# A change to a kernel

A Trainium2 kernel in raw Bass. Each change is traced through the code before it is run; then its result is given, and at the end why.

## The inputs

From the reference program:

~~~python
kernel_name = 'mk_xattn_ffn_d2_seqx_r8_1077e9'
~~~

The reference program's inputs, by name, type and shape:

~~~text
x: float32 [4, 256, 256]
ctx_2048: float32 [4, 1601, 256]
pos_BxS2: int32 [4, 1601]
itok_BxS_4096_4607: int32 [4, 256]
itok_BxS_0_1023: int32 [4, 256]
L0_xattn_Wq: float32 [2048, 256]
L0_xattn_Wk: float32 [512, 256]
L0_xattn_Wv: float32 [512, 256]
L0_xattn_Wo: float32 [256, 2048]
L0_xattn_q_norm_w: float32 [128]
L0_xattn_k_norm_w: float32 [128]
L0_ffn_gate_w: float32 [256, 32]
L0_ffn_w_gate: float32 [32, 256, 176]
L0_ffn_w_up: float32 [32, 256, 176]
L0_ffn_w_down: float32 [32, 176, 256]
L0_ffn_sw_gate: float32 [256, 352]
L0_ffn_sw_up: float32 [256, 352]
L0_ffn_sw_down: float32 [352, 256]
L1_xattn_W_kvc: float32 [256, 64]
L1_xattn_W_dq: float32 [256, 96]
L1_xattn_W_uq: float32 [96, 2048]
L1_xattn_W_qr: float32 [96, 1024]
L1_xattn_W_uk: float32 [64, 2048]
L1_xattn_W_kr: float32 [64, 64]
L1_xattn_W_uv: float32 [64, 2048]
L1_xattn_W_o: float32 [2048, 256]
L1_ffn_gate_w: float32 [256, 768]
L1_ffn_up_w: float32 [256, 768]
L1_ffn_down_w: float32 [768, 256]
L1_ffn_gate_scale: float32 [768]
L1_ffn_up_scale: float32 [768]
L1_ffn_down_scale: float32 [256]
~~~

## The kernel

This version passes the check below. Parts that the changes do not touch are left out, as marked.

~~~python
import concourse.bass as bass
from concourse import mybir
from contextlib import ExitStack
import numpy as np
F32 = mybir.dt.float32
BF16 = mybir.dt.bfloat16
I32 = mybir.dt.int32
U32 = mybir.dt.uint32
F16 = mybir.dt.float16
ALU = mybir.AluOpType
ACT = mybir.ActivationFunctionType
AX = mybir.AxisListType
P = 128
B, S, D = 4, 256, 256
# ... lines 15 to 18 left out
KVH, REP, HD = 4, 4, 128
NK = S + CTX
KT = -(-NK // P)
KP = KT * P
BANKS = [(k, min(512, NK - k)) for k in range(0, NK, 512)]
NB = len(BANKS)
PAIRS = (KT + 1) // 2
HALF = HD // 2
# ... lines 27 to 31 left out
TILES = 2 * REP
# ... lines 33 to 50 left out
QUANT_STEPS = 10
class Scope:
# ... lines 53 to 62 left out
    def sb(self, name, shape, dt=F32):
        return self.stack.enter_context(self.nc.sbuf_tensor(f"{self.name}_{name}", shape, dt))
    def ps(self, name, shape, dt=F32):
        return self.stack.enter_context(self.nc.psum_tensor(f"{self.name}_{name}", shape, dt))
    def sem(self, name):
        self.sems.append(self.nc.alloc_semaphore(name=f"{self.name}_{name}"))
        return self.sems[-1]
def wait(eng, sem, value):
    if not isinstance(value, int) or value > 0:
        eng.wait_ge(sem, value)
def prepare(nc, t, x):
    with Scope(nc, "prep") as sc:
# ... lines 75 to 77 left out
        ident = sc.sb("ident", [P, P])
# ... lines 79 to 94 left out
        turned = sc.sb("turned", [P, 2, 4, R1])
# ... lines 96 to 105 left out
        s = {n: sc.sem(n) for n in names}
        kv_in, kv_out, w_in, w_out, rows_out = ([sc.sem(f"{n}{i}") for i in range(2)] for n in ("kv_in", "kv_out", "w_in", "w_out", "rows_out"))
        WEIGHTS = [("wq_l", "wq_s", 4096), ("wkv_l", "wkv_s", 2048), ("wo_l", "wo_s", 4096)]
        with nc.Block() as block:
            @block.sync
            def _(sp):
                sp.dma_start(x[:, :, :], t["x_l"]).then_inc(s["x_in"], 16)
                for dst, src in ((ident, "ident_l"), (pos_i, "pos_l"), (invf, "invf_l")):
                    sp.dma_start(dst[:, :], t[src]).then_inc(s["small_in"], 16)
                sp.dma_start(kv32[:, 0, :, S:KP], t["ctx_l"][0]).then_inc(kv_in[0], 16)
                for dst, src in ((wcat[:, :, 0:KVC], "kvc_l"), (kvcT[:, :], "kvcT_l"), (wkr[:, :], "wkr_l"), (cos[:, :, :], "cosk_l"), (sin[:, :, :], "sink_l")):
                    sp.dma_start(dst, t[src]).then_inc(s["table_in"], 16)
                for i, (src, _, n) in enumerate(WEIGHTS[:2]):
                    sp.dma_start(w32[i][:, :], t[src]).then_inc(w_in[i], 16)
                    if i == 0:
                        sp.dma_start(kv32[:, 1, :, S:KP], t["ctx_l"][1]).then_inc(kv_in[1], 16)
# ... lines 122 to 125 left out
                for b in range(B):
# ... lines 127 to 129 left out
                    if b + 2 < B:
                        sp.wait_ge(s["k_done"], GROUPS_K * (b + 1))
                        sp.dma_start(kv32[:, b % 2, :, S:KP], t["ctx_l"][b + 2]).then_inc(kv_in[b % 2], 16)
# ... lines 133 to 154 left out
            def _(pe):
# ... lines 156 to 189 left out
            def _(act):
                def weight(i):
# ... lines 192 to 194 left out
                    nc.scalar.activation(whl[i % 2][:, 0, :], w32[i % 2][:, :], ACT.Copy).then_inc(s["w_hi"], 1)
                def weight_out(i):
                    _, dst, n = WEIGHTS[i]
# ... lines 198 to 202 left out
                def high(b):
                    for n in (2 * b, 2 * b + 1):
# ... lines 205 to 208 left out
                        nc.scalar.activation(kv32[:, b % 2, :, o:o + P], xT_ps[n % 2][:, :, :], ACT.Copy).then_inc(s["xT_used"], 1)
# ... lines 210 to 212 left out
                    for c in range(DC):
                        nc.scalar.activation(kvhl[:, b % 2, 0, c, :], kv32[:, b % 2, c, :], ACT.Copy).then_inc(s["kv_hi"], 1)
                def values(b):
                    wait(act, rows_out[b % 2], 32 * (b // 2))
                    for q in range(GROUPS_K):
                        m = min(4, CT - 4 * q)
                        act.wait_ge(s["k_done"], GROUPS_K * b + q + 1)
                        nc.scalar.activation(rows[:, b % 2, 4 * q:4 * q + m, 0:KVC], ps[(GROUPS_K * b + q) % 2][:, 0:m, 0:KVC],
                                             ACT.Copy).then_inc(s["k_values"], 1)
                def mean_row(b):
                    act.wait_ge(s["mean_done"], b + 1)
                    act.wait_ge(s["filled"], 5)
                    nc.scalar.activation(mean[:, b, 0:KVC], mean_ps[:, :], ACT.Copy, scale=1.0 / CTX).then_inc(s["mean_ready"], 1)
                high(0)
                act.wait_ge(s["wkr_done"], 1)
                nc.scalar.activation(wcat[:, :, KVC:ROW], w_ps[:, :, :], ACT.Copy).then_inc(s["wcat_ready"], 1)
# ... lines 229 to 243 left out
                nc.scalar.activation(cosines, cosines, ACT.Sin, bias=halfpi[:, 0:1], scale=-1.0).then_inc(s["trig_ready"], 1)
# ... lines 245 to 253 left out
            def _(pool):
# ... lines 255 to 262 left out
                def weight_low(i):
                    n = WEIGHTS[i][2]
                    pool.wait_ge(s["w_hi"], i + 1)
                    nc.gpsimd.tensor_tensor(whl[i % 2][:, 1, :], w32[i % 2][:, :], whl[i % 2][:, 0, :], ALU.subtract).then_inc(s["w_lo"], 1)
                for b in range(B):
                    pool.wait_ge(s["kv_hi"], DC * b + 2)
                    nc.gpsimd.tensor_tensor(kvhl[:, b % 2, 1, 1, :], kv32[:, b % 2, 1, :], kvhl[:, b % 2, 0, 1, :], ALU.subtract).then_inc(s["kv_lo1"], 1)
# ... lines 270 to 272 left out
            def _(dve):
# ... lines 274 to 283 left out
                for n in range(TT):
                    V.tensor_scalar(xh[:, n, :], x[:, n, :], mv[:, n, 0:1], mv[:, n, 1:2], ALU.subtract, ALU.mult).then_inc(s["xhat_ready"], 1)
# ... lines 286 to 290 left out
                def low(b):
                    dve.wait_ge(s["kv_hi"], DC * b + 1)
                    V.tensor_tensor(kvhl[:, b % 2, 1, 0, :], kv32[:, b % 2, 0, :], kvhl[:, b % 2, 0, 0, :], ALU.subtract).then_inc(s["kv_lo0"], 1)
# ... lines 294 to 309 left out
                turns, red = (trig[:, :, a, :, :].rearrange("p b k f -> p b (k f)") for a in (0, 1))
# ... lines 311 to 320 left out
                link(V.scalar_tensor_tensor(red, turns, -TURN[0], angle, ALU.mult, ALU.add))
                low(1)
                link(V.scalar_tensor_tensor(red, turns, -TURN[1], red, ALU.mult, ALU.add))
                rope(1)
                link(V.scalar_tensor_tensor(red, turns, -TURN[2], red, ALU.mult, ALU.add))
                link(V.tensor_scalar(red, red, PI_DOWN, -PI_DOWN, ALU.min, ALU.max))
                link(V.tensor_scalar(turns, red, -1.0, None, ALU.mult))
                V.tensor_tensor(turns, turns, red, ALU.max).then_inc(s["trig_reduced"], 1)
                low(2)
                rope(2)
                low(3)
# ... lines 332 to 348 stand in the diff
def tasks_of(place, prep, first, last):
    found = []
    for kind, n in place:
        if kind[-1] == "-":
            if not first:
                found.append((kind[:-1], n, -1))
        elif kind in ("AT", "WO"):
            if not last:
                found.append((kind, n, 0))
        elif prep:
            found.append((kind, n, 1))
    return found
def projected(i, prep):
    return [x for place in SLOTS[i - 1] for x in place if x[0] in ("KV", "Q")] if i and prep else []
def attend(nc, t, x, groups=GROUPS):
    with Scope(nc, "att") as sc:
        kvT = sc.sb("kvT", [P, 2, 2, DC, KP], BF16)
        tab = sc.sb("tab", [P, 2, 2, KT, HALF])
        wkv = sc.sb("wkv", [P, 2, 2, DC, 2 * HD], BF16)
        wq = sc.sb("wq", [P, 2, 2, DC, REP * HD], BF16)
        wo = sc.sb("wo", [P, 2, 2, REP, D], BF16)
        kw, qw, ident = sc.sb("kw", [P, HD]), sc.sb("qw", [P, HD]), sc.sb("ident", [P, P])
# ... lines 371 to 377 left out
        scaled, cosd, sind = (sc.sb(n, [P, REP, HD]) for n in ("scaled", "cosd", "sind"))
        rs = sc.sb("rs", [P, REP])
        rs_first = sc.sb("rs_first", [P, len(POOL_ORDER), REP])
        kp = sc.sb("kp", [P, 2 * PAIRS, HD])
        qp = sc.sb("qp", [P, 2, REP, HD])
        K = sc.sb("K", [P, 2, 2, KP], BF16)
        V = sc.sb("V", [P, 2, KT, 2, HD], BF16)
        Q = sc.sb("Q", [P, 2, 2, TILES, P], BF16)
        mx = sc.sb("mx", [P, 2, NB])
        negmax = sc.sb("negmax", [P, 4])
        es = sc.sb("es", [P, 4, NB])
        rsum, rinv = sc.sb("rsum", [P, 4]), sc.sb("rinv", [P, 4])
# ... lines 390 to 395 stand in the diff
        scores = sc.ps("scores", [P, NB * 512])
        pT_ps = [sc.ps(f"pT{i}", [P, 4, P]) for i in range(2)]
# ... lines 398 to 412 stand in the diff
            return min(2, KT - 2 * j)
        def quad(i):
            return min(4, KT - 4 * i)
        def each_group(eng, group, tail):
            group(0, 0, True, groups > 1)
            group(1, 1, False, groups > 2)
            if groups > 4:
                with eng.Fori(1, groups // 2 - 1) as p:
                    group(2 * p, 0, False, True)
                    group(2 * p + 1, 1, False, True)
            if groups > 2:
                group(groups - 2, 0, False, True)
                group(groups - 1, 1, False, False)
            tail(groups)
# ... lines 427 to 433 stand in the diff
                    for dst, src in ((wkv[:, par, :, :, :].rearrange("p a c n -> p (a c n)"), t["wkv_s"][h]),
                                     (kvT[:, par, :, :, :].rearrange("p a c k -> p (a c k)"), t["kv_s"][b])):
# ... lines 436 to 458 stand in the diff
                        bk, bn, bg = before.pop()
                        wait(pe, s[FREE[bk]], nth(bk, bn, bg))
                    before.append((kind, n, gt))
                    if kind == "KV":
                        if n == 0:
                            pe.wait_ge(load[par], 32 * (gt // 2 + 1))
                        for m in range(pair(n)):
                            o = aux[:, m * 256:(m + 1) * 256]
                            k0 = (2 * n + m) * P
                            for c in range(DC):
                                for a, w in ((0, 0), (0, 1), (1, 0)):
                                    last = nc.tensor.matmul(o, kvT[:, par, a, c, k0:k0 + P], wkv[:, par, w, c, :],
                                                            start=(c, a, w) == (0, 0, 0), stop=(c, a) == (DC - 1, 1))
                    elif kind == "Q":
                        if n == 0:
                            pe.wait_ge(wq_load[par], 16 * (gt // 2 + 1))
                        for c in range(DC):
# ... lines 476 to 497 stand in the diff
                                                        start=(m, a, w) == (0, 0, 0), stop=(m, a) == (REP - 1, 1))
# ... lines 499 to 509 stand in the diff
                                                    start=(a, w) == (0, 0), stop=a == 1)
                        last.then_inc(s["qk_done"], 1)
                def turn_probs(tile, i, j):
                    wait(pe, s["exp_done"], NB * tile + j + 1)
                    wait(pe, s["pt_lo"], NB * tile + j - 1)
                    for m in range(quad(j)):
                        k0 = (4 * j + m) * P
                        last = nc.tensor.transpose(pT_ps[j % 2][:, m, :], prob[:, i % 2, k0:k0 + P], ident[:, :])
                    last.then_inc(s["pt_done"], 1)
                def apply_values(tile, i, j, g, par):
                    if i == 0 and j == 0:
                        pe.wait_ge(s["v_lo"], nth("KV", PAIRS - 1, g))
                    if j == 0:
                        wait(pe, s["o_done"], tile)
                    pe.wait_ge(s["pt_lo"], NB * tile + j + 1)
                    for m in range(quad(j)):
                        k = 4 * j + m
                        for a, w in ((0, 0), (0, 1), (1, 0)):
                            last = nc.tensor.matmul(out_ps[:, i % 2, :], pT[:, i % 2, a, k, :], V[:, par, k, w, :],
                                                    start=(k, a, w) == (0, 0, 0), stop=(k, a) == (KT - 1, 1))
                    if j == NB - 1:
                        last.then_inc(s["pv_done"], 1)
                def slot(i, g, u, first, prep, last):
                    ahead, amid, behind = (tasks_of(place, prep, first, last) for place in SLOTS[i])
                    old = not (first and i == 0) and not (last and i > 0)
                    tile, oi = TILES * g + i - 1, (i - 1) % TILES
                    og, opar = (g, u) if i else (g - 1, 1 - u)
# ... lines 537 to 543 left out
                    if old:
                        apply_values(tile, oi, 0, og, opar)
                        turn_probs(tile, oi, 2)
                        apply_values(tile, oi, 1, og, opar)
                        turn_probs(tile, oi, 3)
                    for x_ in amid:
                        task(*x_, g, u)
                    if old:
                        apply_values(tile, oi, 2, og, opar)
                        apply_values(tile, oi, 3, og, opar)
                    for x_ in behind:
                        task(*x_, g, u)
# ... lines 556 to 562 stand in the diff
                    bk, bn, _ = before.pop()
# ... lines 564 to 580 stand in the diff
                def step(k):
                    eng.wait_ge(linked, base + k)
                if kind == "KV":
                    m, raw, weight, ss, out = pair(n), kvraw[:, n % 4, :, 0:HD], kw, kss[:, n % 4, :], kp[:, 2 * n:2 * n + pair(n), :]
                    cos, sin = (tab[:, par, a, 2 * n:2 * n + m, :] for a in range(2))
                    shape = [P, m, HALF]
                    eng.wait_ge(s["kvraw_ready"], nth("KV", n, g))
                else:
                    m, raw, weight, ss, out = REP, qraw[:, n, :, :], qw, qss[:, n, :], qp[:, n, :, :]
                    shape = [P, m, HALF]
                    cos, sin = (tab[:, par, a, n:n + 1, :].to_broadcast(shape) for a in range(2))
                    eng.wait_ge(s["qraw_ready"], nth("Q", n, g))
                a, b, c = scaled[:, 0:m, :], cosd[:, 0:m, :], sind[:, 0:m, :]
                eng.tensor_tensor(a, raw[:, 0:m, :], weight[:, :].unsqueeze(1).to_broadcast([P, m, HD]), ALU.mult).then_inc(linked, 1)
# ... lines 595 to 597 left out
                eng.tensor_tensor(c[:, :, 0:HALF], a[:, :, HALF:HD], sin, ALU.mult).then_inc(linked, 1)
                eng.tensor_tensor(c[:, :, HALF:HD], a[:, :, 0:HALF], sin, ALU.mult).then_inc(linked, 1)
                scale = rs_first[:, order, 0:m] if first else rs[:, 0:m]
                if not first:
                    eng.wait_ge(s["k_ss" if kind == "KV" else "q_ss"], nth(kind, n, g))
                    eng.tensor_tensor(scale, ss[:, 0:m], eps[:, 0 if kind == "KV" else 1, 0:m], ALU.add).then_inc(linked, 1)
                step(3)
                eng.tensor_tensor(b[:, :, 0:HALF], b[:, :, 0:HALF], c[:, :, 0:HALF], ALU.subtract).then_inc(linked, 1)
                if not first:
                    step(5)
                    eng.tensor_tensor(scale, scale, nhalf[:, 0:m], ALU.pow).then_inc(linked, 1)
                else:
                    step(4)
                    eng.wait_ge(s["norm_first"], 2 * order + 2)
# ... lines 612 to 620 stand in the diff
            def _(act):
                def task(kind, n, ahead, g, u):
                    gt = g + ahead
# ... lines 624 to 630 stand in the diff
                        wait(act, s["kp_done"], nth("KV", n, gt) - 4)
                        wait(act, s["v_lo"], nth("KV", n, gt) - 4)
                        nc.scalar.activation(kvraw[:, n % 4, 0:m, :], bank[:, 0:m, :], ACT.Copy).then_inc(s["kvraw_ready"], 1)
                    elif kind == "Q":
# ... lines 635 to 642 stand in the diff
                        if n == 0:
                            wait(act, s["pv_done"], TILES * (gt - 1))
                        act.wait_ge(s["kvraw_ready"], nth("KV", n, gt))
                        nc.scalar.activation(V[:, par, 2 * n:2 * n + m, 0, :], kvraw[:, n % 4, 0:m, HD:2 * HD], ACT.Copy).then_inc(s["vhi_ready"], 1)
                def probs_high(tile, i, j):
                    act.wait_ge(s["pt_done"], NB * tile + j + 1)
                    m = quad(j)
                    nc.scalar.activation(pT[:, i % 2, 0, 4 * j:4 * j + m, :], pT_ps[j % 2][:, 0:m, :], ACT.Copy).then_inc(s["pt_hi"], 1)
                def exponent(tile, i, k):
                    if k == 0:
                        act.wait_ge(s["negmax_ready"], tile + 1)
# ... lines 654 to 662 stand in the diff
                    tile, oi = TILES * g + i, (i - 1) % TILES
                    old = not (first and i == 0) and not (last and i > 0)
                    if old:
# ... lines 666 to 672 stand in the diff
                        task(*x_, g, u)
                    if old:
                        probs_high(tile - 1, oi, 2)
                    if not last:
                        exponent(tile, i, 0)
                    if old:
                        probs_high(tile - 1, oi, 3)
                    if not last:
# ... lines 681 to 695 left out
            def _(dve):
                def task(kind, n, ahead, g, u):
                    gt = g + ahead
                    par = (u + ahead) % 2
                    if kind in ("KV", "Q"):
                        return
                    if kind == "WO":
                        dve.wait_ge(s["wo_done"], nth("WO", n, gt))
                        tile = 2 * (gt // KVH) + n
# ... lines 705 to 713 stand in the diff
                        dve.wait_ge(s["kvraw_ready"], nth("KV", n, gt))
                        for q in range(m):
                            k_rows = kvraw[:, n % 4, q, 0:HD]
                            last = nc.vector.scalar_tensor_tensor(kjunk[:, n % 4, q, :], k_rows, 1.0 / HD, k_rows,
                                                                  ALU.mult, ALU.mult, accum_out=kss[:, n % 4, q:q + 1])
                        last.then_inc(s["k_ss"], 1)
                        dve.wait_ge(s["vhi_ready"], nth("KV", n, gt))
                        nc.vector.tensor_tensor(V[:, par, 2 * n:2 * n + m, 1, :], kvraw[:, n % 4, 0:m, HD:2 * HD], V[:, par, 2 * n:2 * n + m, 0, :],
                                                ALU.subtract).then_inc(s["v_lo"], 1)
                    elif kind == "Q":
                        dve.wait_ge(s["qraw_ready"], nth("Q", n, gt))
# ... lines 725 to 728 left out
                def row_max(tile, i):
                    for k, (lo, n) in enumerate(BANKS):
                        dve.wait_ge(s["qk_done"], NB * tile + k + 1)
                        nc.vector.reduce_max(mx[:, i % 2, k:k + 1], scores[:, lo:lo + n], AX.X).then_inc(s["bank_max"], 1)
                    dve.wait_ge(s["bank_max"], NB * tile + NB)
                    nc.vector.tensor_reduce(negmax[:, i % 4:i % 4 + 1], mx[:, i % 2, :], AX.X, ALU.max, negate=True).then_inc(s["negmax_ready"], 1)
                def row_sum(tile, i):
                    dve.wait_ge(s["exp_done"], NB * tile + NB)
                    nc.vector.reduce_sum(rsum[:, i % 4:i % 4 + 1], es[:, i % 4, :], AX.X).then_inc(s["sum_ready"], 1)
                    dve.wait_ge(s["sum_ready"], tile + 1)
                    nc.vector.reciprocal(rinv[:, i % 4:i % 4 + 1], rsum[:, i % 4:i % 4 + 1]).then_inc(s["rinv_ready"], 1)
                def probs_low(tile, i, j):
                    dve.wait_ge(s["pt_hi"], NB * tile + j + 1)
                    m = quad(j)
                    nc.vector.tensor_tensor(pT[:, i % 2, 1, 4 * j:4 * j + m, :], pT_ps[j % 2][:, 0:m, :], pT[:, i % 2, 0, 4 * j:4 * j + m, :],
                                            ALU.subtract).then_inc(s["pt_lo"], 1)
                def slot(i, g, u, first, prep, last):
                    ahead, amid, behind = (tasks_of(place, prep, first, last) for place in SLOTS[i])
                    tile, oi = TILES * g + i, (i - 1) % TILES
                    old = not (first and i == 0) and not (last and i > 0)
                    if old:
                        probs_low(tile - 1, oi, 0)
                        probs_low(tile - 1, oi, 1)
                    if not last:
                        row_max(tile, i)
                    for x_ in ahead:
                        task(*x_, g, u)
                    if old:
                        row_sum(tile - 1, oi)
                        probs_low(tile - 1, oi, 2)
                        probs_low(tile - 1, oi, 3)
                    for kind, n in projected(i, prep):
                        raw_rows(kind, n, g + 1, 1 - u)
                    for x_ in amid + behind:
                        task(*x_, g, u)
                dve.wait_ge(s["pad"], 4)
                dve.wait_ge(s["const"], 48)
                dve.wait_ge(s["seg_in"], 16)
                nc.vector.tensor_copy(segt[:, :], segt_i[:, :]).then_inc(s["row_ready"], 1)
# ... lines 768 to 770 left out
                for b in range(B):
                    tiles = slice(b * TT // B, (b + 1) * TT // B)
                    nc.vector.tensor_scalar(first_row[:, tiles], segt[:, tiles], float(b * TAB_ROWS), None, ALU.add).then_inc(s["row_ready"], 1)
# ... lines 774 to 782 left out
            def _(pool):
                def prep(g, par):
# ... lines 785 to 788 left out
                nc.gpsimd.memset(prob[:, :, NK:KP], 0.0).then_inc(s["pad"], 1)
                nc.gpsimd.memset(eps[:, 0, :], RMS_EPS).then_inc(s["pad"], 1)
                nc.gpsimd.memset(eps[:, 1, :], RMS_EPS * HD).then_inc(s["pad"], 1)
                pool.wait_ge(s["pad"], 4)
                pool.wait_ge(s["const"], 48)
                for order, (kind, n) in enumerate(POOL_ORDER):
                    ss, m = (kss[:, n % 4, :], pair(n)) if kind == "KV" else (qss[:, n, :], REP)
                    scale = rs_first[:, order, 0:m]
                    pool.wait_ge(s["k_ss" if kind == "KV" else "q_ss"], nth(kind, n, 0))
                    nc.gpsimd.tensor_tensor(scale, ss[:, 0:m], eps[:, 0 if kind == "KV" else 1, 0:m], ALU.add).then_inc(s["norm_first"], 1)
                    pool.wait_ge(s["norm_first"], 2 * order + 1)
                    nc.gpsimd.tensor_tensor(scale, scale, nhalf[:, 0:m], ALU.pow).then_inc(s["norm_first"], 1)
                pool.wait_ge(s["kp_done"], PAIRS)
                pool.wait_ge(s["qp_done"], 2)
# ... lines 803 to 838 left out
NCONST = CONST["zero"].stop
NCAST = CONST["upto"].stop
SPAN = 512
STEPS = TOK // SPAN
def normalize(nc, t, name, x, hhl, h32=None, loads=(), rows=None):
    with Scope(nc, name) as sc:
        xn = sc.sb("xn", [P, TT, D])
        stats, mv, nhalf, ident = sc.sb("stats", [P, TT, 6]), sc.sb("mv", [P, TT, 2]), sc.sb("nhalf", [P, TT]), sc.sb("ident", [P, P])
        ps = [sc.ps(f"t{i}", [P, DC, P]) for i in range(4)]
        names = ["ident_in", "half_set", "stat", "var_ready", "rstd_ready", "xn_ready", "t_done", "t_hi", "t_lo", "rows_out"]
        s = {n: sc.sem(n) for n in names}
        with nc.Block() as block:
            @block.sync
            def _(sp):
                sp.dma_start(ident[:, :], t["ident_l"]).then_inc(s["ident_in"], 16)
                for dst, src, loaded in loads:
                    sp.dma_start(dst, src).then_inc(loaded, 16)
# ... lines 856 to 860 left out
            def _(pool):
# ... lines 862 to 866 left out
            def _(pe):
# ... lines 868 to 875 left out
            def _(act):
                for n in range(TT):
                    act.wait_ge(s["t_done"], n + 1)
                    if h32 is not None:
                        nc.scalar.activation(h32[:, :, n * P:(n + 1) * P], ps[n % 4][:, :, :], ACT.Copy).then_inc(s["t_lo"], 1)
                        continue
                    nc.scalar.activation(hhl[:, 0, :, n * P:(n + 1) * P], ps[n % 4][:, :, :], ACT.Copy).then_inc(s["t_hi"], 1)
            @block.vector
            def _(dve):
# ... lines 885 to 892 left out
                for n in range(TT):
                    nc.vector.tensor_scalar(xn[:, n, :], x[:, n, :], mv[:, n, 0:1], mv[:, n, 1:2], ALU.subtract, ALU.mult).then_inc(s["xn_ready"], 1)
                for n in range(TT if h32 is None else 0):
                    dve.wait_ge(s["t_hi"], n + 1)
                    nc.vector.tensor_tensor(hhl[:, 1, :, n * P:(n + 1) * P], ps[n % 4][:, :, :], hhl[:, 0, :, n * P:(n + 1) * P],
                                            ALU.subtract).then_inc(s["t_lo"], 1)
def route(nc, t, x, h32, sel, selb, gates, wabs, wvo, loads):
    with Scope(nc, "route") as sc:
# ... lines 901 to 908 left out
        s = {n: sc.sem(n) for n in ["gw_in", "logits_done", "sig_ready", "step", "wide_in", "a_done", "a_used"]}
# ... lines 910 to 914 left out
        with nc.Block() as block:
            @block.tensor
            def _(pe):
# ... lines 918 to 933 left out
            def _(act):
                act.wait_ge(s["step"], 1)
                nc.scalar.activation(sig[:, :, :], logit[:, :, :], ACT.Sigmoid).then_inc(s["sig_ready"], 1)
                for i in range(2):
                    act.wait_ge(s["a_done"], i + 1)
                    nc.scalar.activation(wabs[:, 8 * i:8 * i + 8, :], a_ps[i][0:QC, :].rearrange("p (m k) -> p m k", m=8), ACT.Copy).then_inc(s["a_used"], 1)
                for h in range(H1):
                    act.wait_ge(s["a_done"], h + 3)
                    nc.scalar.activation(wvo[KVC * (h % 2):KVC * (h % 2) + KVC, h // 2, :], a_ps[(h + 2) % 4][0:KVC, 0:D], ACT.Copy).then_inc(s["a_used"], 1)
            @block.vector
            def _(dve):
# ... lines 945 to 987 left out
def experts(nc, t, x, wabs, wvo, wq):
    with Scope(nc, "moe") as sc:
# ... lines 990 to 992 left out
        const, cast, ones = sc.sb("const", [P, NCONST]), sc.sb("cast", [P, NCAST], BF16), sc.sb("ones", [P, P], BF16)
        ident = sc.sb("ident", [P, P])
# ... lines 995 to 1019 left out
        s = {n: sc.sem(n) for n in names}
        load, stored, gathered, back = ([sc.sem(f"{n}{i}") for i in range(r)] for n, r in (("load", WRING), ("stored", YRING), ("gathered", XRING), ("back", 2)))
# ... lines 1022 to 1038 left out
        with nc.Block() as block:
            @block.sync
            def _(sp):
                sp.wait_ge(s["const_in"], 16)
                sp.dma_start(t["xrow_s"][EMPTY:EMPTY + 1, :], const[0:1, CONST["zero"]]).then_inc(s["zero_out"], 16)
# ... lines 1044 to 1061 left out
            def _(pool):
# ... lines 1063 to 1082 left out
            def _(pe):
# ... lines 1084 to 1095 left out
                    nc.tensor.matmul(base_ps, tiles_of[:, :], cast[0:E_ALL, CONST["before"]], start=True, stop=True)
# ... lines 1097 to 1156 left out
            def _(act):
# ... lines 1158 to 1161 left out
                def rows_turned(i):
                    act.wait_ge(s["xt_done"], i + 1)
                    wait(act, s["up_done"], SHARED + i - 2)
                    nc.scalar.activation(xT[:, i % 3, :, :], xt_ps[i % 2][:, 0:DC * P].rearrange("p (c n) -> p c n", c=DC), ACT.Copy).then_inc(s["xt_sb"], 1)
                def result(i):
                    act.wait_ge(s["y_done"], SHARED + i + 1)
                    wait(act, stored[i % YRING], 16 * (i // YRING))
                    nc.scalar.activation(ysb[:, i % YRING, :], y_ps[i % 2][:, 0:D], ACT.Copy).then_inc(s["y_sb"], 1)
# ... lines 1170 to 1177 left out
            def _(dve):
# ... lines 1179 to 1186 left out
                def tiles_and_slots():
                    dve.wait_ge(s["const_in"], 16)
                    V.tensor_copy(cast[:, :], const[:, 0:NCAST]).then_inc(s["cast_done"], 1)
# ... lines 1190 to 1195 left out
                    V.tensor_scalar(begun[:, :], const[0:E_ALL, CONST["slot"]], last_tile[:, 0:1], None, ALU.is_ge).then_inc(s["begun_ready"], 1)
# ... lines 1197 to 1239 left out
                def shares(k):
                    done = 3 * k
                    def then(ins, m):
                        ins.then_inc(s["share_step"], 1)
                        dve.wait_ge(s["share_step"], done + m)
# ... lines 1245 to 1247 left out
                def quantize(n):
                    part = slice(PART * n, PART * n + PART)
                    w, done = w8[:, part], QUANT_STEPS * n
                    def then(ins, k):
                        ins.then_inc(s["quant"], 1)
                        dve.wait_ge(s["quant"], done + k)
# ... lines 1254 to 1295 left out
def window_attention(nc, t, x, hhl, wabs, wvo):
    with Scope(nc, "win") as sc:
# ... lines 1298 to 1306 left out
        ident = sc.sb("ident", [P, P])
# ... lines 1308 to 1325 left out
        s = {n: sc.sem(n) for n in names}
        near_in = [sc.sem(f"near_in{i}") for i in range(DEPTH)]
# ... lines 1328 to 1338 left out
        with nc.Block() as block:
            @block.sync
            def _(sp):
                for n in range(NSTEP):
                    wait(sp, s["o_done"], n - DEPTH + 1)
# ... lines 1344 to 1348 left out
            def _(pe):
# ... lines 1350 to 1375 left out
                def keys(n):
# ... lines 1377 to 1380 left out
                    last.then_inc(s["kt_done"], 1)
# ... lines 1382 to 1393 left out
                def turn(n):
                    pe.wait_ge(s["pr_ready"], n + 1)
                    pe.wait_ge(s["pr_mean"], n + 1)
                    wait(pe, s["pt_ready"], n - 1)
                    for m in range(STEP_BLOCKS):
                        last = nc.tensor.transpose(b8[4 + n % 2][0:BK + 1, m * P:(m + 1) * P], pr[:, n % 3, m, :], ident[:, :])
                    last.then_inc(s["pt_done"], 1)
                def value(n):
# ... lines 1402 to 1405 left out
                    last.then_inc(s["o_done"], 1)
# ... lines 1407 to 1426 left out
            def _(act):
                act.wait_ge(s["in_"], 160)
                nc.scalar.activation(wdq[:, 0, :, :], wdq32[:, :, :], ACT.Copy).then_inc(s["w_hi"], 1)
                for i, w in enumerate((wabs, wqr32, wqt32)):
                    nc.scalar.activation(parts[i][:, 0, :, :], w[:, :, :], ACT.Copy).then_inc(s["parts_hi"], 1)
# ... lines 1432 to 1450 left out
                def copy_out(n):
# ... lines 1452 to 1455 left out
                    src = b8[6][0:KVC, :].rearrange("p (t g e) -> p e g t", g=H1 // 2, e=2)
# ... lines 1457 to 1470 left out
            def _(pool):
# ... lines 1472 to 1491 left out
            def _(dve):
# ... lines 1493 to 1572 left out
def feed_forward(nc, t, x, hhl, wq):
    with Scope(nc, "ffn") as sc:
# ... lines 1575 to 1584 left out
        with nc.Block() as block:
            @block.sync
            def _(sp):
# ... lines 1588 to 1592 left out
            def _(pe):
# ... lines 1594 to 1612 left out
            def _(act):
# ... lines 1614 to 1625 left out
            def _(dve):
# ... lines 1627 to 1670 left out
def layout(i):
# ... lines 1672 to 1686 left out
    def turned(a):
# ... lines 1688 to 1753 left out
~~~

## The check

Each version is built for the chip and then run in the instruction-level simulator with its race detector on. The run must end, and the outputs must be finite and agree with the reference within bounds. A version can fail by a data race, a semaphore race, a deadlock, NaN or inf, wrong values, a read of memory that it has not written, or a refusal by the build. The simulator fills memory that was never written with NaN and refuses most reads of bytes that still belong to an earlier tile. The race detector takes semaphore waits and drains, with what follows from them, as order. Queue order serves between TensorE's matmuls and transposes, except in the row-tile case below; on another engine it does not order a compute instruction's write after an earlier compute instruction's read, whatever the distance. It also counts as data races, when nothing orders them, two engines on one PSUM bank and 32-partition quadrant, reads included; two matmuls from different row tiles of one tiling mode into one bank and quadrant; and two Pool instructions in which different Q7 cores both read or both write the same 16 partitions, the cores being counted from each operand's start partition. A wait on an engine's compute instruction covers its earlier compute instructions. Most reads of SBUF or PSUM bytes last written under another tensor's name are refused, padding included.

## Change 1, to the kernel above

~~~diff
--- before.py
+++ after.py
@@ -332,17 +332,18 @@
                 rope(3)
 SLOTS = [
     ([], [("KV", 0)], [("KV", 1)]),
-    ([("AT-", 1)], [("KV", 2)], [("WO-", 1)]),
-    ([], [("Q", 0)], [("KV", 3)]),
-    ([], [("Q", 1)], [("KV", 4)]),
-    ([("KT", 0)], [("KV", 5)], [("KV", 6)]),
-    ([("AT", 0)], [("KV", 7)], [("QT", 0)]),
-    ([("KT", 1)], [("WO", 0)], [("QT", 1)]),
-    ([("KT", 2)], [("KT", 3)], []),
+    ([("AT-", 1)], [("KV", 2)], []),
+    ([], [("WO-", 1), ("Q", 0)], [("KV", 3)]),
+    ([("KT", 0)], [("Q", 1)], [("KV", 4)]),
+    ([("QT", 0)], [("KV", 5)], [("KV", 6)]),
+    ([("AT", 0), ("KT", 1)], [("KV", 7)], [("QT", 1)]),
+    ([("KT", 2)], [("WO", 0)], []),
+    ([("KT", 3)], [], []),
 ]
 FIRST_GROUP = [("KV", 0), ("KV", 1), ("KV", 2), ("Q", 0), ("KV", 3), ("Q", 1), ("KV", 4), ("KV", 5), ("KV", 6),
                ("KV", 7), ("QT", 0), ("QT", 1), ("KT", 0), ("KT", 1), ("KT", 2), ("KT", 3)]
 POOL_ORDER = [x for x in FIRST_GROUP if x[0] in ("KV", "Q")]
+TURNS = [("KT", 0), ("QT", 0), ("AT", 0), ("KT", 1), ("QT", 1), ("KT", 2), ("KT", 3)]
 PER_GROUP = {"KV": PAIRS, "Q": 2, "KT": NB, "QT": 2, "AT": 2, "WO": 2}
 ROPE_STEPS = 8
 ROPE_STEPS_FIRST = 6
@@ -390,6 +391,9 @@
         prob = sc.sb("prob", [P, 2, KP])
         pT = sc.sb("pT", [P, 2, 2, KT, P], BF16)
         attn = sc.sb("attn", [P, TILES, HD])
+        khl = sc.sb("khl", [P, 2, KP], BF16)
+        qhl = sc.sb("qhl", [P, 2, REP * HD], BF16)
+        ahl = sc.sb("ahl", [P, 2, TILES, HD], BF16)
         aT = sc.sb("aT", [P, 2, 2, REP, P], BF16)
         segt_i, segt, first_row = sc.sb("segt_i", [P, TT], I32), sc.sb("segt", [P, TT]), sc.sb("first_row", [P, TT], U32)
         windows = sc.sb("windows", [P, 2, WIN * ROW])
@@ -398,15 +402,17 @@
         out_ps = sc.ps("out", [P, 2, HD])
         aux = sc.ps("aux", [P, 512])
         names = ["const", "pad", "kv_done", "kvraw_ready", "vhi_ready", "k_ss", "v_lo", "q_done", "qraw_ready", "q_ss",
-                 "kt_done", "kt_hi", "kt_lo", "qt_done", "qt_hi", "qt_lo", "at_done", "at_hi", "at_lo",
+                 "kt_hi", "kt_lo", "qt_hi", "qt_lo", "at_hi", "at_lo", "turning",
                  "wo_done", "x_added", "kp_done", "qp_done", "rope", "rope_first", "norm_first", "qk_done", "bank_max", "negmax_ready",
                  "exp_done", "pt_done", "pt_hi", "pt_lo", "pv_done", "sum_ready", "rinv_ready", "o_done", "seg_in", "row_ready"]
         s = {n: sc.sem(n) for n in names}
         load, wq_load, tab_load = ([sc.sem(f"{n}{i}") for i in range(2)] for n in ("load", "wq_load", "tab_load"))
         wo_load = [sc.sem(f"wo_load{i}") for i in range(2)]
+        kt_in = [sc.sem(f"kt_in{i}") for i in range(NB)]
+        qt_in, at_in = ([sc.sem(f"{n}{i}") for i in range(2)] for n in ("qt_in", "at_in"))
         gathered, stored = ([sc.sem(f"{n}{i}") for i in range(2)] for n in ("gathered", "stored"))
-        DONE = {"KV": "kv_done", "Q": "q_done", "KT": "kt_done", "QT": "qt_done", "AT": "at_done", "WO": "wo_done"}
-        FREE = {"KV": "kvraw_ready", "Q": "qraw_ready", "KT": "kt_lo", "QT": "qt_lo", "AT": "at_lo", "WO": "x_added"}
+        DONE = {"KV": "kv_done", "Q": "q_done", "WO": "wo_done"}
+        FREE = {"KV": "kvraw_ready", "Q": "qraw_ready", "WO": "x_added"}
         def nth(kind, n, g):
             return PER_GROUP[kind] * g + n + 1
         def pair(j):
@@ -427,7 +433,7 @@
         with nc.Block() as block:
             @block.sync
             def _(sp):
-                def load_group(n, par, b, h):
+                def load_keys(n, par, b, h):
                     if not isinstance(n, int) or n >= 2:
                         sp.wait_ge(s["kp_done"], nth("KV", PAIRS - 1, n - 2))
                         sp.wait_ge(s["qp_done"], nth("Q", 1, n - 2))
@@ -436,23 +442,64 @@
                         sp.dma_start(dst, src).then_inc(load[par], 16)
                     sp.dma_start(wq[:, par, :, :, :].rearrange("p a c n -> p (a c n)"), t["wq_s"][h]).then_inc(wq_load[par], 16)
                     sp.dma_start(tab[:, par, :, :, :].rearrange("p a k f -> p (a k f)"), t["tab_s"][b]).then_inc(tab_load[par], 16)
-                    if isinstance(n, int) and n == 0:
-                        for dst, src in ((kw, "kw_l"), (qw, "qw_l"), (ident, "ident_l")):
-                            sp.dma_start(dst[:, :], t[src]).then_inc(s["const"], 16)
-                        sp.dma_start(segt_i[:, :], t["segt_l"]).then_inc(s["seg_in"], 16)
+                def load_out(n, par, h):
                     if not isinstance(n, int) or n >= 2:
                         sp.wait_ge(s["wo_done"], nth("WO", 1, n - 2))
                     sp.dma_start(wo[:, par, :, :, :].rearrange("p a h n -> p (a h n)"), t["wo_s"][h]).then_inc(wo_load[par], 16)
-                load_group(0, 0, 0, 0)
-                load_group(1, 1, 0, 1)
-                if groups > 2:
-                    with sp.Fori(1, groups // 2) as p:
-                        for u in range(2):
-                            load_group(2 * p + u, u, p // 2, 2 * (p % 2) + u)
+                def turn(dst, src, done, value, turned):
+                    sp.wait_ge(done, value)
+                    sp.sem_inc(s["turning"], 1)
+                    sp.dma_start_transpose(dst, src).then_inc(turned, 16)
+                def turn_task(kind, n, g, u):
+                    for a, half in enumerate(("hi", "lo")):
+                        if kind == "KT":
+                            keys = slice(512 * n, 512 * n + P * quad(n))
+                            turn(K[:, 1 - u, a, keys].rearrange("p (j k) -> p j k", k=P), khl[:, a, keys], s["kt_" + half], nth("KT", n, g + 1), kt_in[n])
+                        elif kind == "QT":
+                            turn(Q[:, 1 - u, a, REP * n:REP * n + REP, :], qhl[:, a, :], s["qt_" + half], nth("QT", n, g + 1), qt_in[n])
+                        else:
+                            turn(aT[:, n, a, :, :], ahl[:, a, REP * n:REP * n + REP, :].rearrange("p h d -> p (h d)"), s["at_" + half], nth("AT", n, g), at_in[n])
+                def turns(g, u, prep):
+                    for kind, n in TURNS:
+                        if prep or kind == "AT":
+                            turn_task(kind, n, g, u)
+                load_keys(0, 0, 0, 0)
+                for dst, src in ((kw, "kw_l"), (qw, "qw_l"), (ident, "ident_l")):
+                    sp.dma_start(dst[:, :], t[src]).then_inc(s["const"], 16)
+                sp.dma_start(segt_i[:, :], t["segt_l"]).then_inc(s["seg_in"], 16)
+                load_out(0, 0, 0)
+                load_keys(1, 1, 0, 1)
+                load_out(1, 1, 1)
+                for kind, n in FIRST_GROUP:
+                    if kind in ("QT", "KT"):
+                        turn_task(kind, n, -1, 1)
+                load_keys(2, 0, 0, 2)
+                turns(0, 0, True)
+                turn_task("AT", 1, 0, 0)
+                load_out(2, 0, 2)
+                load_keys(3, 1, 0, 3)
+                turns(1, 1, True)
+                with sp.Fori(2, groups // 2) as q:
+                    turn_task("AT", 1, 2 * q - 3, 1)
+                    load_out(2 * q - 1, 1, 2 * ((q + 1) % 2) + 1)
+                    load_keys(2 * q, 0, q // 2, 2 * (q % 2))
+                    turns(2 * q - 2, 0, True)
+                    turn_task("AT", 1, 2 * q - 2, 0)
+                    load_out(2 * q, 0, 2 * (q % 2))
+                    load_keys(2 * q + 1, 1, q // 2, 2 * (q % 2) + 1)
+                    turns(2 * q - 1, 1, True)
+                turn_task("AT", 1, groups - 3, 1)
+                load_out(groups - 1, 1, KVH - 1)
+                turns(groups - 2, 0, True)
+                turn_task("AT", 1, groups - 2, 0)
+                turns(groups - 1, 1, False)
+                turn_task("AT", 1, groups - 1, 1)
             @block.tensor
             def _(pe):
                 before = []
                 def task(kind, n, ahead, g, u):
+                    if kind in ("KT", "QT", "AT"):
+                        return
                     gt = g + ahead
                     par = (u + ahead) % 2
                     if before:
@@ -476,22 +523,10 @@
                             for a, w in ((0, 0), (0, 1), (1, 0)):
                                 last = nc.tensor.matmul(aux[:, :], kvT[:, par, a, c, n * P:(n + 1) * P], wq[:, par, w, c, :],
                                                         start=(c, a, w) == (0, 0, 0), stop=(c, a) == (DC - 1, 1))
-                    elif kind == "KT":
-                        pe.wait_ge(s["kp_done"], nth("KV", min(2 * n + 1, PAIRS - 1), gt))
-                        for m in range(quad(n)):
-                            last = nc.tensor.transpose(aux[:, m * P:(m + 1) * P], kp[:, 4 * n + m, :], ident[:, :])
-                    elif kind == "QT":
-                        pe.wait_ge(s["qp_done"], nth("Q", n, gt))
-                        for m in range(REP):
-                            last = nc.tensor.transpose(aux[:, m * P:(m + 1) * P], qp[:, n, m, :], ident[:, :])
-                    elif kind == "AT":
-                        pe.wait_ge(s["o_done"], TILES * gt + 4 * n + 4)
-                        for m in range(REP):
-                            last = nc.tensor.transpose(aux[:, m * P:(m + 1) * P], attn[:, 4 * n + m, :], ident[:, :])
                     else:
                         if n == 0:
                             pe.wait_ge(wo_load[par], 16 * (gt // 2 + 1))
-                        pe.wait_ge(s["at_lo"], nth("AT", n, gt))
+                        pe.wait_ge(at_in[n], 32 * (gt + 1))
                         for m in range(REP):
                             for a, w in ((0, 0), (0, 1), (1, 0)):
                                 last = nc.tensor.matmul(aux[:, 0:D], aT[:, n, a, m, :], wo[:, par, w, m, :],
@@ -499,11 +534,11 @@
                     last.then_inc(s[DONE[kind]], 1)
                 def form_scores(g, u, i):
                     tile = TILES * g + i
-                    if i == 0:
-                        pe.wait_ge(s["qt_lo"], nth("QT", 1, g))
+                    if i % REP == 0:
+                        pe.wait_ge(qt_in[i // REP], 32 * (g + 1))
                     for k, (lo, n) in enumerate(BANKS):
                         if i == 0:
-                            pe.wait_ge(s["kt_lo"], nth("KT", k, g))
+                            pe.wait_ge(kt_in[k], 32 * (g + 1))
                         wait(pe, s["exp_done"], NB * (tile - 1) + k + 1)
                         for a, w in ((0, 0), (0, 1), (1, 0)):
                             last = nc.tensor.matmul(scores[:, lo:lo + n], Q[:, u, a, i, :], K[:, u, w, lo:lo + n],
@@ -556,7 +591,7 @@
                 def group(g, u, first, prep):
                     if before:
                         bk, bn, _ = before.pop()
-                        before.append((bk, bn, g if bk in ("KT", "QT", "KV", "Q") else g - 1))
+                        before.append((bk, bn, g if bk in ("KV", "Q") else g - 1))
                     for i in range(TILES):
                         slot(i, g, u, first, prep, False)
                 def tail(g):
@@ -564,17 +599,17 @@
                     before.append((bk, bn, g - 1))
                     for i in range(3):
                         slot(i, g, 0, False, False, True)
+                pe.wait_ge(s["const"], 48)
                 for kind, n in FIRST_GROUP:
-                    if (kind, n) == ("QT", 0):
-                        pe.wait_ge(s["const"], 48)
                     task(kind, n, 0, 0, 0)
                 each_group(pe, group, tail)
-            def halves(kind, n, gt, par):
+            def halves(kind, n):
                 if kind == "KT":
-                    return [K[:, par, a, 512 * n:512 * n + P * quad(n)] for a in range(2)]
+                    return kp[:, 4 * n:4 * n + quad(n), :].rearrange("p j d -> p (j d)"), [khl[:, a, 512 * n:512 * n + P * quad(n)] for a in range(2)]
                 if kind == "QT":
-                    return [Q[:, par, a, REP * n:REP * n + REP, :].rearrange("p h q -> p (h q)") for a in range(2)]
-                return [aT[:, n, a, :, :].rearrange("p h q -> p (h q)") for a in range(2)]
+                    return qp[:, n, :, :].rearrange("p h d -> p (h d)"), [qhl[:, a, :] for a in range(2)]
+                tiles = slice(REP * n, REP * n + REP)
+                return attn[:, tiles, :].rearrange("p h d -> p (h d)"), [ahl[:, a, tiles, :].rearrange("p h d -> p (h d)") for a in range(2)]
             def rope(eng, order, kind, n, g, par, first=False):
                 linked = s["rope_first" if first else "rope"]
                 base = ROPE_STEPS_FIRST * order if first else ROPE_STEPS * (len(POOL_ORDER) * (g - 1) + order)
@@ -612,9 +647,9 @@
                 eng.tensor_tensor(b[:, :, HALF:HD], b[:, :, HALF:HD], c[:, :, HALF:HD], ALU.add).then_inc(linked, 1)
                 step(ROPE_STEPS_FIRST if first else ROPE_STEPS)
                 if kind == "KV":
-                    wait(eng, s["kt_done"], nth("KT", n // 2, g - 1))
+                    wait(eng, s["kt_lo"], nth("KT", n // 2, g - 1))
                 else:
-                    wait(eng, s["qt_done"], nth("QT", n, g - 1))
+                    wait(eng, s["qt_lo"], nth("QT", n, g - 1))
                 eng.tensor_tensor(out, b, scale.unsqueeze(2).to_broadcast([P, m, HD]), ALU.mult)\
                     .then_inc(s["kp_done" if kind == "KV" else "qp_done"], 1)
             @block.scalar
@@ -624,7 +659,8 @@
                     par = (u + ahead) % 2
                     if kind == "WO":
                         return
-                    act.wait_ge(s[DONE[kind]], nth(kind, n, gt))
+                    if kind in DONE:
+                        act.wait_ge(s[DONE[kind]], nth(kind, n, gt))
                     if kind == "KV":
                         m = pair(n)
                         bank = aux[:, :].rearrange("p (m k) -> p m k", m=2)
@@ -635,8 +671,17 @@
                         wait(act, s["qp_done"], nth("Q", n, gt - 1))
                         nc.scalar.activation(qraw[:, n, :, :].rearrange("p h d -> p (h d)"), aux[:, :], ACT.Copy).then_inc(s["qraw_ready"], 1)
                     else:
-                        hi, _ = halves(kind, n, gt, par)
-                        nc.scalar.activation(hi, aux[:, 0:hi.shape[-1]], ACT.Copy).then_inc(s[kind.lower() + "_hi"], 1)
+                        whole, (hi, _) = halves(kind, n)
+                        if kind == "KT":
+                            act.wait_ge(s["kp_done"], nth("KV", min(2 * n + 1, PAIRS - 1), gt))
+                            wait(act, kt_in[n], 32 * gt)
+                        elif kind == "QT":
+                            act.wait_ge(s["qp_done"], nth("Q", n, gt))
+                            wait(act, qt_in[1 - n], 32 * (gt + n))
+                        else:
+                            act.wait_ge(s["o_done"], TILES * gt + REP * n + REP)
+                            wait(act, at_in[n], 32 * gt)
+                        nc.scalar.activation(hi, whole, ACT.Copy).then_inc(s[kind.lower() + "_hi"], 1)
                 def values_high(kind, n, gt, par):
                     if kind == "KV":
                         m = pair(n)
@@ -654,9 +699,11 @@
                     lo, n = BANKS[k]
                     nc.scalar.activation(prob[:, i % 2, lo:lo + n], scores[:, lo:lo + n], ACT.Exp, bias=negmax[:, i % 4:i % 4 + 1],
                                          scale=1.0, accum_out=es[:, i % 4, k:k + 1]).then_inc(s["exp_done"], 1)
-                def output(tile, i):
+                def output(tile, i, og):
                     act.wait_ge(s["pv_done"], tile + 1)
                     act.wait_ge(s["rinv_ready"], tile + 1)
+                    if i % REP == 0:
+                        wait(act, s["at_lo"], nth("AT", i // REP, og - 1))
                     nc.scalar.activation(attn[:, i, :], out_ps[:, i % 2, :], ACT.Copy, scale=rinv[:, i % 4:i % 4 + 1]).then_inc(s["o_done"], 1)
                 def slot(i, g, u, first, prep, last):
                     ahead, amid, behind = (tasks_of(place, prep, first, last) for place in SLOTS[i])
@@ -666,7 +713,7 @@
                         probs_high(tile - 1, oi, 0)
                         probs_high(tile - 1, oi, 1)
                     if not (first and i < 2) and not (last and i > 1):
-                        output(tile - 2, (i - 2) % TILES)
+                        output(tile - 2, (i - 2) % TILES, g if i >= 2 else g - 1)
                     for kind, n in projected(i, prep):
                         values_high(kind, n, g + 1, 1 - u)
                     for x_ in ahead:
@@ -705,9 +752,9 @@
                         acc = x[:, tile, :] if isinstance(tile, int) else x[:, bass.ds(tile, 1), :].rearrange("p a d -> p (a d)")
                         nc.vector.tensor_tensor(acc, aux[:, 0:D], acc, ALU.add).then_inc(s["x_added"], 1)
                     else:
-                        hi, lo = halves(kind, n, gt, par)
+                        whole, (hi, lo) = halves(kind, n)
                         dve.wait_ge(s[kind.lower() + "_hi"], nth(kind, n, gt))
-                        nc.vector.tensor_tensor(lo, aux[:, 0:hi.shape[-1]], hi, ALU.subtract).then_inc(s[kind.lower() + "_lo"], 1)
+                        nc.vector.tensor_tensor(lo, whole, hi, ALU.subtract).then_inc(s[kind.lower() + "_lo"], 1)
                 def raw_rows(kind, n, gt, par):
                     if kind == "KV":
                         m = pair(n)
~~~

### Trace

1. Hunks in order.
 - SLOTS moves KT, QT, AT and WO-; KV and Q stay in their slots. TURNS is new.
 - Buffers khl, qhl, ahl (bf16) are added.
 - Semaphores kt_done, qt_done, at_done go; kt_in[4], qt_in[2], at_in[2], turning come. DONE and FREE shrink to KV, Q, WO.
 - SP: load_group splits into load_keys and load_out; `dma_start_transpose` calls write K, Q, aT.
 - PE: the KT, QT, AT transposes into aux go; waits move to at_in, qt_in, kt_in.
 - `before` bookkeeping and the const wait change.
 - halves returns the fp32 source and the new hi and lo rows.
 - rope waits on kt_lo and qt_lo. ACT and DVE split from kp, qp, attn in SBUF. output waits on at_lo.

2. Shapes. `khl[:, a, keys]` holds element (k, j*128+d) from kp[k, 4n+j, d]. Transposing each 128-column block gives K[d, 512n+128j+k], what the PE transposes gave. Q and aT follow the same form with REP blocks. The source has 128 partitions and 2-byte elements, the destination is SBUF, and the issuer is SP. The Trainium skill's DMA page allows a transpose only from SP or ACT, with 2-byte data and an SBUF destination; all three hold. Splitting into hi and lo before turning gives the same numbers.

3. Could two transposing streams corrupt each other? Every new transpose is issued by SP, and the skill counts those as one stream. No printed line transposes from ACT or Pool. The DMAs may finish out of order, but the hi and lo halves write different addresses.

4. Semaphore counts. Each (kind, n) posts 16 for hi and 16 for lo, so 32 per group. PE waits `kt_in[k], 32 * (g + 1)`: group 0 needs 32, group 5 needs 192, group 15 needs 512. Can a later round fill an earlier count? The KT write of khl waits `kt_in[n], 32 * gt`, so the earlier pair has fully landed before the next kt_hi lets SP issue. AT has the same wait.
 QT shares one qhl. QT0 of gt waits qt_in[1] at 32*gt; QT1 waits qt_in[0] at 32*(gt+1). In group 0 these are nothing and 32; in group 1 they are 32 and 64. Alternation means each use drains the other, so both the buffer and the count are safe. turning has no printed wait.

5. DVE writes the lo half after `dve.wait_ge(s[kind.lower() + "_hi"], ...)`; ACT incremented that after waiting for the old DMA, so the lo write is also behind the old DMA read.

6. Source reuse. rope rewrites kp after `s["kt_lo"], nth("KT", n // 2, g - 1)`. DVE has then read kp, and its kt_hi wait covers ACT's read. qp is alike. attn is rewritten by output at i=0 and i=4 after at_lo of og-1: in group 1, nth("AT",0,0)=1 and nth("AT",1,0)=2; in group 0 the values are -1 and 0, skipped by wait. The other i follow on the same ACT queue after that semaphore wait. At i=0 and 1 of the next group, og=g-1 is passed, also in the tail.

7. Is K or Q overwritten while PE reads it? KT0 for group g+1 goes to parity 1-u, last read in group g-1. ACT issues its split in slot 3 of g, after exponents that waited negmax_ready of group g, which follows qk_done of those tiles. A wait on a later PE instruction covers earlier ones. SP's kt_hi wait inherits this.
 For aT: AT0 in slot 5 of g follows WO0 in slot 6 of g-1 through the same chain; AT1 in slot 1 of g+1 follows WO1 in slot 2 of g.

8. Does the SP order match the slots? Slots give AT-1 (1), KT0 (3), QT0 (4), AT0 then KT1 and QT1 (5), KT2 (6), KT3 (7). TURNS is KT0, QT0, AT0, KT1, QT1, KT2, KT3, with AT1 issued before the next turns. They agree. The first group runs QT0, QT1, KT0..3 as FIRST_GROUP does. ACT's and DVE's first-group loops are left out.

9. SP loads between them. load_keys(2) waits kp_done 8 and qp_done 2, both from the first group. load_keys(3) comes after AT1 of 0 (slot 1 of group 1) and load_out(2), which waits wo_done 2 (slot 2). KV of group 3 starts in slot 0 of group 2, so its data is on time.
 Fori q=2: AT1 of 1, load_out(3, h=3), load_keys(4, b=1, h=0), turns(2), AT1 of 2, load_out(4, h=0), load_keys(5, h=1), turns(3). With 16 groups the last trip q=7 ends with turns(13); the tail gives AT1 of 13, load_out(15, h=3), turns(14), AT1 of 14, AT0 and AT1 of 15. No group is missing or doubled.

10. Producer checks for a cycle. KT0 in slot 3 needs KV1, projected in slot 0 with its sums in slot 1. QT0 in slot 4 needs Q0 (projected 2, sums 3). KT1 in slot 5 needs KV3 (2, 3). QT1 at the end of slot 5 needs Q1 (3, 4) and the QT0 turn from slot 4. KT2 in slot 6 needs KV5 (4, 5). KT3 in slot 7 needs KV7 (5, 6). Each DVE sum precedes the ACT wait that needs it.
 WO-1 in slot 2 waits at_in[1]; AT1 was split in slot 1. PE's next Q0 waits x_added, which DVE issues after probs_low 2 and 3, whose PE turns precede amid. No cycle shows.

11. aux and `before`. Only KV, Q and WO use aux. A group's last aux task is WO0 in slot 6, so at the next group's start `else g - 1` names it rightly; before group 0 it is KV7 with g=0. Thus the bank is not rewritten before its reader ends. The removed transposes take their aux waits with them, and ACT and DVE now read SBUF.

12. Tail and constants. Tail runs slots 0 to 2, so AT-1 (1) and WO-1 (2) both run. `pe.wait_ge(s["const"], 48)` now stands first, but SP loads those three right after load_keys(0), with no PE dependency.

13. Space. With KT=15 the growth is khl 7680 + qhl 2048 + ahl 4096 = 13824 bytes. The printed attend buffers are already large (kvT alone 30720), but WIN and ROW, which size windows, and lines 371 to 377 are left out, so no total can be formed. This stays a possible refusal.

14. Weighing. No race, wrong count or cycle was found. The riskiest new access is the shared qhl, rewritten while a DMA may read it; `wait(act, qt_in[1 - n], 32 * (gt + n))` closes it. The residual risks are SBUF space and the builder's view of the 3-D transpose destination. The forecast is a pass.

Verdict before the run: it passes the check (chance of passing: 77 in 100).

### Result

The version passed the check.

## Why change 1 passed

A near version failed with a data race:

~~~text
PsumBankConflict: PSUM bank conflict (core 0): DVE READ(att_out) and the earlier PE WRITE(att_out) both use PSUM bank 6, partitions 0-31, and nothing orders them: the earlier instruction is PE instruction #444 and engine DVE is only synchronized with PE instructions through #416.
Prior Instruction I-1457 :  PE Matmult out=[dt.float32@att_out_set+128:[[256, 128], [1, 128]]] in=[dt.bfloat16@att_V_set+1792:[[7680, 128], [1, 128]], dt.bfloat16@att_pT_set+6656:[[7680, 128], [1, 128]]] start_tensor_calc=False stop_tensor_calc=False tile_size=(128, 128) tile_position=(0, 0) 
[cut]
~~~

From that version to this one (the hunks that bear on the fault; 7 others are left out):

~~~diff
--- before.py
+++ after.py
@@ -391,6 +391,7 @@
         prob = sc.sb("prob", [P, 2, KP])
         pT = sc.sb("pT", [P, 2, 2, KT, P], BF16)
+        attn = sc.sb("attn", [P, TILES, HD])
         khl = sc.sb("khl", [P, 2, KP], BF16)
-        qhl = sc.sb("qhl", [P, 2, 2, REP * HD], BF16)
+        qhl = sc.sb("qhl", [P, 2, REP * HD], BF16)
         ahl = sc.sb("ahl", [P, 2, TILES, HD], BF16)
         aT = sc.sb("aT", [P, 2, 2, REP, P], BF16)
@@ -557,5 +557,4 @@
                     if j == 0:
                         wait(pe, s["o_done"], tile)
-                        wait(pe, s["o_lo"], tile - 1)
                     pe.wait_ge(s["pt_lo"], NB * tile + j + 1)
                     for m in range(quad(j)):
@@ -608,5 +607,8 @@
                 if kind == "KT":
                     return kp[:, 4 * n:4 * n + quad(n), :].rearrange("p j d -> p (j d)"), [khl[:, a, 512 * n:512 * n + P * quad(n)] for a in range(2)]
-                return qp[:, n, :, :].rearrange("p h d -> p (h d)"), [qhl[:, n, a, :] for a in range(2)]
+                if kind == "QT":
+                    return qp[:, n, :, :].rearrange("p h d -> p (h d)"), [qhl[:, a, :] for a in range(2)]
+                tiles = slice(REP * n, REP * n + REP)
+                return attn[:, tiles, :].rearrange("p h d -> p (h d)"), [ahl[:, a, tiles, :].rearrange("p h d -> p (h d)") for a in range(2)]
             def rope(eng, order, kind, n, g, par, first=False):
                 linked = s["rope_first" if first else "rope"]
@@ -699,6 +704,6 @@
                     act.wait_ge(s["rinv_ready"], tile + 1)
                     if i % REP == 0:
-                        wait(act, at_in[i // REP], 32 * og)
-                    nc.scalar.activation(ahl[:, 0, i, :], out_ps[:, i % 2, :], ACT.Copy, scale=rinv[:, i % 4:i % 4 + 1]).then_inc(s["o_done"], 1)
+                        wait(act, s["at_lo"], nth("AT", i // REP, og - 1))
+                    nc.scalar.activation(attn[:, i, :], out_ps[:, i % 2, :], ACT.Copy, scale=rinv[:, i % 4:i % 4 + 1]).then_inc(s["o_done"], 1)
                 def slot(i, g, u, first, prep, last):
                     ahead, amid, behind = (tasks_of(place, prep, first, last) for place in SLOTS[i])
@@ -780,8 +785,4 @@
                     dve.wait_ge(s["sum_ready"], tile + 1)
                     nc.vector.reciprocal(rinv[:, i % 4:i % 4 + 1], rsum[:, i % 4:i % 4 + 1]).then_inc(s["rinv_ready"], 1)
-                def output_low(tile, i):
-                    dve.wait_ge(s["o_done"], tile + 1)
-                    nc.vector.scalar_tensor_tensor(ahl[:, 1, i, :], out_ps[:, i % 2, :], rinv[:, i % 4:i % 4 + 1], ahl[:, 0, i, :],
-                                                   ALU.mult, ALU.subtract).then_inc(s["o_lo"], 1)
                 def probs_low(tile, i, j):
                     dve.wait_ge(s["pt_hi"], NB * tile + j + 1)
@@ -798,6 +799,4 @@
                     if not last:
                         row_max(tile, i)
-                    if not (first and i < 2) and not (last and i > 1):
-                        output_low(tile - 2, (i - 2) % TILES)
                     for x_ in ahead:
                         task(*x_, g, u)
~~~

The riskiest place is reading `out_ps`. It is `[P, 2, HD]` in fp32: 2 × 128 × 4 = 1024 bytes per partition, so both `i % 2` halves lie in one 2 KiB bank, bank 6 by the message. The PSUM skill page decides the case: two engines may not touch one bank and quadrant at once, whatever the address.

In the passing version only ACT reads the bank, in `output`, into SBUF `attn`. That read waits `pv_done` for `tile + 1`. PE starts the next tile only after `wait(pe, s["o_done"], tile)`. DVE takes its low half from `attn` through `halves`, after `at_hi`, so it never enters the bank.

The near version had `output_low` read `out_ps` on DVE, and for that read PE waited only `wait(pe, s["o_lo"], tile - 1)`. PE could then write tile n while DVE still read tile n-1. The message fits. The write is at +128 (odd half), V offset 1792 is k = 7, and pT offset 6656 = 3840 + 1920 + 896 is the odd tile, a = 1, k = 7: the end of quad 1. DVE was synchronized only through #416, not #444. Likely DVE was reading tile 0 while PE wrote tile 1, both in slot 2. The message does not name the tiles.

On a chip. No chip run of this version is shown, and a pass in the simulator leaves that open.

The trace in hindsight. The forecast was right. Step 1 is false in one detail that does not bear on the result: `AT-` 1 and `AT` 0 keep their places in slots 1 and 5, and only KT, QT and WO- move. Steps 4 to 6 carry it: the counts 32, 192 and 512 recount, `qt_in[1 - n]` guards the shared `qhl`, and `at_lo` guards `attn`. Step 11 clears `aux`, but no step examines `out_ps`, the bank where the near version broke. Step 13's KT=15 rested on left-out lines; the message's pT row of 7680 = 2 × 2 × 15 × 128 confirms it. Step 9's 16 groups, step 8's first-group ACT and DVE loops and step 10's rope timing also rest on unseen lines. The pass settles for this check, build included, the doubts over SBUF space and the 3-D transpose destination.

To carry over. When a drain of matmul results is split into high and low halves, check which engines read the PSUM bank and whether PE's next write, even to the other half of that bank, waits for every one of those reads.
